# Graph attention with residual, then a layer-normalised top-two mixture of experts

A Trainium2 kernel in raw Bass, and a series of changes to it. Each change is traced through the code, then its result is given.

The kernel first folds the weight products on the tensor engine, then `project` runs over G = 8 groups of 512 rows to build split-fp16 keys, values and queries, the queries going to `q_dram`. The attention loop runs T = 32 row tiles in C = 8 column chunks: scores, adjacency product, threshold mask, softmax with its maximum, transposed probabilities and the product with `v`, ending in `x1_out`, which is stored to `x1_dram`. The expert phase loads each tile into `y_in`, normalises it, forms top-two gates and adds E = 8 gated expert products into `acc`. One region, `work`, is carved anew for each phase, and PSUM banks and two-slot buffers rotate by index. Each engine has its own queue, and hand-written semaphore counts order transfers, writes and reads, including many between instructions of one queue.

## The inputs

The reference program's inputs, by name, type and shape:

~~~text
x: float32 [4096, 512]
adj: float32 [4096, 4096]
L0_gnn_key: float32 [4096, 512]
L0_gnn_value: float32 [4096, 512]
L0_gnn_Wq: float32 [512, 512]
L0_gnn_bq: float32 [512]
L0_gnn_Wk: float32 [512, 512]
L0_gnn_bk: float32 [512]
L0_gnn_Wv: float32 [512, 512]
L0_gnn_bv: float32 [512]
L0_gnn_Wm: float32 [512, 512]
L0_gnn_bm: float32 [512]
L0_ffn_Wg: float32 [512, 8]
L0_ffn_bg: float32 [8]
L0_ffn_We: float32 [8, 512, 512]
L0_ffn_be: float32 [8, 512]
~~~

## The kernel

This version passes the check below.

~~~python
from contextlib import ExitStack
import concourse.bass as bass
from concourse import mybir
F32 = mybir.dt.float32
F16 = mybir.dt.float16
U32 = mybir.dt.uint32
ALU = mybir.AluOpType
ACT = mybir.ActivationFunctionType
AX_X = mybir.AxisListType.X
P = 128
NEG = -1e9
THRESHOLD = 1e-5
EPS = 1e-5
WS = 16.0
def graph_attention_moe_kernel(nc, x, adj, keyT, valueT, Wq, bq, Wk, bk, Wv, bv, WmT, bm, Wg, bg, WeT, be, out):
    N, D = x.shape
    E = WeT.shape[0]
    KC = D // P
    T = N // P
    GT = D // P
    G = T // GT
    GW = GT * P
    CW = 512
    C = N // CW
    MT = CW // P
    SS = WS * float(N) ** 0.5
    assert D == 512 and GW == 512 and SS == 1024.0
    ctx = ExitStack()
    with ctx:
        def sb(name, shape, dt):
            return ctx.enter_context(nc.sbuf_tensor(name, shape, dt))
        def sem(name):
            return ctx.enter_context(nc.semaphore(name))
        key_region = sb("key_region", [P, 2 * KC * N], F16)
        val_region = sb("val_region", [P, 2 * T * D], F16)
        work = sb("work", [P, 17408], F32)
        kT = key_region[:, :].rearrange("p (h k n) -> p h k n", h=2, k=KC)
        v = val_region[:, :].rearrange("p (h t d) -> p h t d", h=2, t=T)
        we = key_region[:, :].rearrange("p (h e k o) -> p h e k o", h=2, e=E, k=KC)
        raw = val_region[:, 0:8 * KC * D].bitcast(F32).rearrange("p (w k d) -> p w k d", w=4, k=KC)
        wq_raw, wk_raw, wv_raw, wmT_raw = (raw[:, i] for i in range(4))
        taken = [0]
        def carve(words):
            at = taken[0]
            taken[0] += words
            assert taken[0] <= 17408, taken
            return work[:, at:at + words]
        foldA = carve(KC * D).bitcast(F16).rearrange("p (h k d) -> p h k d", h=2, k=KC)
        foldV = carve(KC * D).bitcast(F16).rearrange("p (h k d) -> p h k d", h=2, k=KC)
        g_row = carve(D)
        key_in = carve(KC * GW).rearrange("p (k n) -> p k n", k=KC)
        val_in = carve(KC * GW).rearrange("p (k n) -> p k n", k=KC)
        x_in = carve(GT * D).rearrange("p (t d) -> p t d", t=GT)
        vT = carve(KC * GW).bitcast(F16).rearrange("p (h k n) -> p h k n", h=2, k=KC)
        xnT = carve(KC * GW).bitcast(F16).rearrange("p (h k n) -> p h k n", h=2, k=KC)
        q_out = carve(KC * GW).bitcast(F16).rearrange("p (t h k n) -> p t h k n", t=GT, h=2, k=KC)
        r_junk = carve(D)
        x_wide = [q_out.rearrange("p t h k n -> p (t h k n)").bitcast(F32)[:, i * D:(i + 1) * D]
                  .rearrange("p (k n) -> p k n", k=KC) for i in range(2)]
        taken[0] = 0
        w = carve(N)
        prob = carve(N)
        adj_in = carve(N).rearrange("p (c n) -> p c n", c=C)
        s_adj = carve(2 * CW).rearrange("p (b n) -> p b n", b=2)
        s_abs = carve(2 * CW).rearrange("p (b n) -> p b n", b=2)
        pT = carve(2 * MT * P).bitcast(F16).rearrange("p (b h m n) -> p b h m n", b=2, h=2, m=MT)
        q_in = carve(KC * P).bitcast(F16).rearrange("p (h k n) -> p h k n", h=2, k=KC)
        x_res = carve(D)
        x1_out = carve(D)
        taken[0] = 0
        we_in = carve(2 * KC * D).rearrange("p (b k o) -> p b k o", b=2, k=KC)
        y_in = carve(2 * D).rearrange("p (b d) -> p b d", b=2)
        yn = carve(D)
        ynT = carve(2 * KC * P).bitcast(F16).rearrange("p (b h k n) -> p b h k n", b=2, h=2, k=KC)
        ynT32 = carve(KC * P).rearrange("p (k n) -> p k n", k=KC)
        acc = carve(2 * D).rearrange("p (b d) -> p b d", b=2)
        ident = sb("ident", [P, P], F32)
        ones = sb("ones", [P, P], F32)
        neg_half = sb("neg_half", [P, GT], F32)
        c_row = sb("c_row", [P, D], F32)
        bq_col = sb("bq_col", [P, KC], F32)
        bk_col = sb("bk_col", [P, KC], F32)
        bv_col = sb("bv_col", [P, KC], F32)
        bm_row = sb("bm_row", [1, D], F32)
        bg_row = sb("bg_row", [1, E], F32)
        be_in = sb("be_in", [E, D], F32)
        wg = sb("wg", [P, KC, E], F32)
        u_col = sb("u_col", [P, KC], F32)
        c0 = sb("c0", [P, 1], F32)
        r_tmp = sb("r_tmp", [P, GT], F32)
        r_all = sb("r_all", [P, T], F32)
        r_cur = sb("r_cur", [P, 1], F32)
        stats = sb("stats", [P, GT, 6], F32)
        moments = sb("moments", [P, GT, 2], F32)
        var_eps = sb("var_eps", [P, GT], F32)
        rstd = sb("rstd", [P, GT], F32)
        max_part = sb("max_part", [P, C], F32)
        row_max = sb("row_max", [P, 1], F32)
        exp_bias = sb("exp_bias", [P, 1], F32)
        sum_part = sb("sum_part", [P, C], F32)
        row_sum = sb("row_sum", [P, 1], F32)
        row_sum_ws = sb("row_sum_ws", [P, 1], F32)
        inv_sum = sb("inv_sum", [P, 1], F32)
        iota_e = sb("iota_e", [P, E], F32)
        logits = sb("logits", [P, E], F32)
        top8 = sb("top8", [P, 8], F32)
        top_idx = sb("top_idx", [P, 8], U32)
        top_idx_f = sb("top_idx_f", [P, 8], F32)
        gap = sb("gap", [P, 1], F32)
        egap = sb("egap", [P, 1], F32)
        den = sb("den", [P, 1], F32)
        gate = sb("gate", [P, 2], F32)
        gate_1 = sb("gate_1", [P, E], F32)
        gate_2 = sb("gate_2", [P, E], F32)
        gates = sb("gates", [P, E], F32)
        gates_ws = sb("gates_ws", [P, 2, E], F32)
        gatesT = sb("gatesT", [E, P], F32)
        ps = ctx.enter_context(nc.psum_tensor("ps", [P, 8, 512], F32))
        tr_bank = lambda i: ps[:, i % 4, :]
        mm_bank = lambda i: ps[:, 4 + i % 4, :]
        s_bank = lambda c: ps[:, c % 2, :]
        pT_bank = lambda c: ps[:, 2 + c % 2, :]
        o_bank = ps[:, 4, :]
        y_bank = lambda e: ps[:, e % 4, :]
        ynT_bank = ps[:, 5, :]
        gate_bank = ps[:, 6, 0:E]
        gateT_bank = ps[0:E, 6, 128:256]
        bias_bank = ps[:, 7, :]
        q_dram = nc.dram_tensor("q_scratch", (T, P, 2 * KC * P), F16, kind="Internal").ap()
        x1_dram = nc.dram_tensor("x1_scratch", (T, P, D), F32, kind="Internal").ap()
        x_tiles = x.rearrange("(t p) d -> t p d", p=P)
        x_groups = x.rearrange("(t p) d -> p t d", p=P)
        keyT_v = keyT.rearrange("(k p) n -> p k n", p=P)
        valueT_v = valueT.rearrange("(k p) n -> p k n", p=P)
        adj_tiles = adj.rearrange("(t p) n -> t p n", p=P)
        out_tiles = out.rearrange("(t p) d -> t p d", p=P)
        weT_v = WeT.rearrange("e (k p) o -> e p k o", p=P)
        w_loaded = sem("w_loaded")
        b_loaded = sem("b_loaded")
        consts_ready = sem("consts_ready")
        ident_step = sem("ident_step")
        ones_ready = sem("ones_ready")
        wait_passed = sem("wait_passed")
        bias_cols_wide = sem("bias_cols_wide")
        fold_mm = sem("fold_mm")
        fold_hi = sem("fold_hi")
        fold_out = sem("fold_out")
        key_loaded = sem("key_loaded")
        key_hi = sem("key_hi")
        key_lo = sem("key_lo")
        val_loaded = sem("val_loaded")
        val_hi = sem("val_hi")
        val_lo = sem("val_lo")
        x_loaded = sem("x_loaded")
        stats_done = sem("stats_done")
        moments_done = sem("moments_done")
        var_done = sem("var_done")
        rstd_done = sem("rstd_done")
        xn_done = sem("xn_done")
        r_done = sem("r_done")
        r_kept = sem("r_kept")
        xnT_mm = sem("xnT_mm")
        xnT_hi = sem("xnT_hi")
        xnT_lo = sem("xnT_lo")
        proj_mm = sem("proj_mm")
        proj_hi = sem("proj_hi")
        proj_lo = sem("proj_lo")
        q_stored = sem("q_stored")
        q_loaded = sem("q_loaded")
        adj_loaded = [sem(f"adj_loaded{c}") for c in range(C)]
        xres_loaded = sem("xres_loaded")
        rcur_done = sem("rcur_done")
        s_mm = sem("s_mm")
        s_read = sem("s_read")
        abs_done = sem("abs_done")
        mask_done = sem("mask_done")
        w_done = sem("w_done")
        max_done = sem("max_done")
        bias_done = sem("bias_done")
        exp_done = sem("exp_done")
        pT_mm = sem("pT_mm")
        pT_hi = sem("pT_hi")
        pT_lo = sem("pT_lo")
        pv_mm = sem("pv_mm")
        sum_done = sem("sum_done")
        sum_ws_done = sem("sum_ws_done")
        inv_done = sem("inv_done")
        xc_done = sem("xc_done")
        x1_done = sem("x1_done")
        x1_stored = sem("x1_stored")
        we_loaded = [sem(f"we_loaded{b}") for b in range(2)]
        we_hi = sem("we_hi")
        we_lo = sem("we_lo")
        y_loaded = [sem(f"y_loaded{b}") for b in range(2)]
        ystats_done = sem("ystats_done")
        ymom_done = sem("ymom_done")
        yvar_done = sem("yvar_done")
        yrstd_done = sem("yrstd_done")
        yn_done = sem("yn_done")
        ynT_mm = sem("ynT_mm")
        ynT_act = sem("ynT_act")
        ynT_lo = sem("ynT_lo")
        gate_mm = sem("gate_mm")
        gate_step = sem("gate_step")
        egap_done = sem("egap_done")
        gates_done = sem("gates_done")
        gateT_mm = sem("gateT_mm")
        gateT_out = sem("gateT_out")
        bias_mm = sem("bias_mm")
        acc_start = sem("acc_start")
        y_mm = sem("y_mm")
        y_added = sem("y_added")
        out_stored = [sem(f"out_stored{b}") for b in range(2)]
        is0 = lambda g: isinstance(g, int) and g == 0
        isl = lambda g, n: isinstance(g, int) and g == n - 1
        block = ctx.enter_context(nc.Block())
        @block.sync
        def _(sp):
            with nc.allow_non_contiguous_dma(reason="small bias columns"):
                for col, src in ((bq_col, bq), (bk_col, bk), (bv_col, bv)):
                    sp.dma_start(col[:, :], src.rearrange("(k p) -> p k", p=P)).then_inc(b_loaded, 16)
                sp.dma_start(wg[:, :, :], Wg.rearrange("(k p) e -> p k e", p=P)).then_inc(b_loaded, 16)
            sp.dma_start(bm_row[:, :], bm.rearrange("(a d) -> a d", a=1)).then_inc(b_loaded, 16)
            sp.dma_start(bg_row[:, :], bg.rearrange("(a d) -> a d", a=1)).then_inc(b_loaded, 16)
            sp.dma_start(be_in[:, :], be).then_inc(b_loaded, 16)
            for dst, src in ((wq_raw, Wq), (wk_raw, Wk), (wv_raw, Wv), (wmT_raw, WmT)):
                sp.dma_start(dst, src.rearrange("(k p) d -> p k d", p=P)).then_inc(w_loaded, 16)
            def load_group(g):
                sp.dma_start(val_in, valueT_v[:, :, bass.ds(g * GW, GW)]).then_inc(val_loaded, 16)
                sp.dma_start(x_in, x_groups[:, bass.ds(g * GT, GT), :]).then_inc(x_loaded, 16)
                sp.dma_start(key_in, keyT_v[:, :, bass.ds(g * GW, GW)]).then_inc(key_loaded, 16)
            load_group(0)
            with sp.Fori(0, G - 1) as g:
                sp.wait_ge(val_lo, g + 1)
                sp.dma_start(val_in, valueT_v[:, :, bass.ds(g * GW + GW, GW)]).then_inc(val_loaded, 16)
                sp.wait_ge(xnT_mm, g * GT + GT)
                sp.wait_ge(r_done, g * GT + GT)
                sp.dma_start(x_in, x_groups[:, bass.ds(g * GT + GT, GT), :]).then_inc(x_loaded, 16)
                sp.wait_ge(key_lo, g + 1)
                sp.dma_start(key_in, keyT_v[:, :, bass.ds(g * GW + GW, GW)]).then_inc(key_loaded, 16)
                sp.wait_ge(proj_lo, g * 8 + 8)
                sp.dma_start(q_dram[bass.ds(g * GT, GT)].rearrange("t p f -> p t f"),
                             q_out.rearrange("p t h k n -> p t (h k n)")).then_inc(q_stored, 16)
            sp.wait_ge(proj_lo, G * 8)
            sp.dma_start(q_dram[T - GT:T].rearrange("t p f -> p t f"),
                         q_out.rearrange("p t h k n -> p t (h k n)")).then_inc(q_stored, 16)
            sp.wait_ge(r_kept, G)
            sp.wait_ge(proj_mm, G * 8)
            sp.wait_ge(q_stored, 16 * G)
            sp.dma_start(q_in, q_dram[0]).then_inc(q_loaded, 16)
            for c in range(C):
                sp.dma_start(adj_in[:, c, :], adj_tiles[0, :, c * CW:(c + 1) * CW]).then_inc(adj_loaded[c], 16)
            sp.dma_start(x_res, x_tiles[0]).then_inc(xres_loaded, 16)
            def residual_io(t):
                sp.wait_ge(x1_done, t + 1)
                sp.dma_start(x_res, x_tiles[t + 1]).then_inc(xres_loaded, 16)
                sp.dma_start(x1_dram[t], x1_out).then_inc(x1_stored, 16)
            def attend_io(t):
                for c in range(C):
                    sp.wait_ge(s_read, t * C - C + c + 1)
                    sp.dma_start(adj_in[:, c, :], adj_tiles[t, :, c * CW:(c + 1) * CW]).then_inc(adj_loaded[c], 16)
                sp.wait_ge(s_mm, t * C)
                sp.dma_start(q_in, q_dram[t]).then_inc(q_loaded, 16)
            attend_io(1)
            with sp.Fori(2, T) as t:
                attend_io(t)
                residual_io(t - 2)
            residual_io(T - 2)
            sp.wait_ge(exp_done, T * C)
            for e in range(2):
                sp.dma_start(we_in[:, e], weT_v[e]).then_inc(we_loaded[e], 16)
            sp.wait_ge(x1_done, T)
            sp.dma_start(x1_dram[T - 1], x1_out).then_inc(x1_stored, 16)
            sp.wait_ge(pT_mm, T * C)
            sp.wait_ge(x1_stored, 16 * T)
            for b in range(2):
                sp.dma_start(y_in[:, b], x1_dram[b]).then_inc(y_loaded[b], 16)
            for e in range(2, E):
                sp.wait_ge(we_lo, e - 1)
                sp.dma_start(we_in[:, e % 2], weT_v[e]).then_inc(we_loaded[e % 2], 16)
            def expert_io(t, b, last):
                if not last:
                    sp.wait_ge(acc_start, t + 1)
                    sp.dma_start(y_in[:, b], x1_dram[t + 2]).then_inc(y_loaded[b], 16)
                sp.wait_ge(y_added, t * E + E)
                sp.dma_start(out_tiles[t], acc[:, b]).then_inc(out_stored[b], 16)
            with sp.Fori(0, T // 2 - 1) as i:
                expert_io(i * 2, 0, False)
                expert_io(i * 2 + 1, 1, False)
            expert_io(T - 2, 0, True)
            expert_io(T - 1, 1, True)
            for b in range(2):
                sp.wait_ge(out_stored[b], 16 * (T // 2))
        @block.gpsimd
        def _(pool):
            nc.gpsimd.memset(ident[:, :], 0.0).then_inc(ident_step, 1)
            pool.wait_ge(ident_step, 1)
            nc.gpsimd.affine_select(out=ident[:, :], in_=ident[:, :], compare_op=ALU.not_equal, fill=1.0, base=0,
                                    pattern=[[-1, P]], channel_multiplier=1).then_inc(consts_ready, 1)
            for e in range(E):
                last = nc.gpsimd.memset(iota_e[:, e:e + 1], float(e))
            last.then_inc(consts_ready, 1)
            nc.gpsimd.memset(neg_half[:, :], -0.5).then_inc(ident_step, 1)
            pool.wait_ge(ident_step, 2)
            with pool.Fori(0, G) as g:
                pool.wait_ge(var_done, g + 1)
                nc.gpsimd.tensor_tensor(rstd[:, :], var_eps[:, :], neg_half[:, :], ALU.pow).then_inc(rstd_done, 1)
            with pool.Fori(0, T) as t:
                pool.wait_ge(yvar_done, t + 1)
                nc.gpsimd.tensor_tensor(rstd[:, 0:1], var_eps[:, 0:1], neg_half[:, 0:1], ALU.pow).then_inc(yrstd_done, 1)
        @block.scalar
        def _(act):
            for i in range(2 * KC):
                act.wait_ge(fold_mm, i + 1)
                dst = (foldA if i < KC else foldV)[:, 0, i % KC, :]
                nc.scalar.activation(dst, ps[:, i, :], ACT.Copy, scale=WS).then_inc(fold_hi, 1)
            def project(g):
                act.wait_ge(val_loaded, g * 16 + 16)
                if not is0(g):
                    act.wait_ge(proj_mm, g * 8)
                nc.scalar.activation(vT[:, 0], val_in, ACT.Copy).then_inc(val_hi, 1)
                for s in range(GT):
                    act.wait_ge(xnT_mm, g * GT + s + 1)
                    nc.scalar.activation(xnT[:, 0, :, s * P:(s + 1) * P],
                                         tr_bank(s).rearrange("p (k n) -> p k n", k=KC), ACT.Copy).then_inc(xnT_hi, 1)
                    act.wait_ge(proj_mm, g * 8 + s + 1)
                    nc.scalar.activation(v[:, 0, g * GT + s, :], mm_bank(s), ACT.Copy).then_inc(proj_hi, 1)
                act.wait_ge(key_loaded, g * 16 + 16)
                nc.scalar.activation(kT[:, 0, :, bass.ds(g * GW, GW)], key_in, ACT.Copy).then_inc(key_hi, 1)
                for j in range(KC):
                    act.wait_ge(proj_mm, g * 8 + 4 + j + 1)
                    if j == 0 and not is0(g):
                        act.wait_ge(q_stored, g * 16)
                    nc.scalar.activation(q_out[:, :, 0, j, :], mm_bank(j).rearrange("p (t n) -> p t n", t=GT),
                                         ACT.Identity, bias=u_col[:, j:j + 1]).then_inc(proj_hi, 1)
            act.wait_ge(fold_out, 2 * KC + 3)
            project(0)
            with act.Fori(1, G) as g:
                project(g)
            def absolute(t, c):
                act.wait_ge(s_read, t * C + c + 1)
                if not (is0(t) and c < 2):
                    act.wait_ge(w_done, t * C + c - 1)
                nc.scalar.activation(s_abs[:, c % 2, :], s_adj[:, c % 2, :], ACT.Abs).then_inc(abs_done, 1)
            def exponent(t, c):
                if c == 0:
                    act.wait_ge(bias_done, t + 1)
                if not is0(t):
                    act.wait_ge(pT_mm, t * C - C + c + 1)
                nc.scalar.activation(prob[:, c * CW:(c + 1) * CW], w[:, c * CW:(c + 1) * CW], ACT.Exp,
                                     bias=exp_bias[:, :], scale=1.0 / SS,
                                     accum_out=sum_part[:, c:c + 1]).then_inc(exp_done, 1)
            def high_half(t, c):
                act.wait_ge(pT_mm, t * C + c + 1)
                if not (is0(t) and c < 2):
                    act.wait_ge(pv_mm, t * C + c - 1)
                nc.scalar.activation(pT[:, c % 2, 0], pT_bank(c).rearrange("p (m n) -> p m n", m=MT),
                                     ACT.Copy).then_inc(pT_hi, 1)
            act.wait_ge(proj_lo, G * 8)
            act.wait_ge(q_stored, G * 16)
            for c in range(C):
                absolute(0, c)
            def attend(t):
                for c in range(4):
                    exponent(t - 1, c)
                absolute(t, 0)
                for c in range(4, 6):
                    exponent(t - 1, c)
                absolute(t, 1)
                for c in range(6, C):
                    exponent(t - 1, c)
                for c in range(C):
                    high_half(t - 1, c)
                    if c + 2 < C:
                        absolute(t, c + 2)
            attend(1)
            with act.Fori(2, T) as t:
                attend(t)
            for c in range(C):
                exponent(T - 1, c)
            for c in range(C):
                high_half(T - 1, c)
            def expert_hi(e):
                act.wait_ge(we_loaded[e % 2], 16 * (e // 2 + 1))
                nc.scalar.activation(we[:, 0, e], we_in[:, e % 2], ACT.Copy, scale=WS).then_inc(we_hi, 1)
            def prep(t, b):
                act.wait_ge(ynT_mm, t + 1)
                if not is0(t):
                    if not (isinstance(t, int) and t == 1):
                        act.wait_ge(y_mm, t * E - E)
                    act.wait_ge(gate_mm, t)
                src = ynT_bank.rearrange("p (k n) -> p k n", k=KC)
                nc.scalar.activation(ynT[:, b, 0], src, ACT.Copy)
                nc.scalar.activation(ynT32, src, ACT.Copy).then_inc(ynT_act, 1)
                act.wait_ge(gate_step, t * 8 + 5)
                nc.scalar.activation(egap[:, :], gap[:, :], ACT.Exp).then_inc(egap_done, 1)
                act.wait_ge(gateT_mm, t + 1)
                nc.scalar.activation(gatesT[:, :], gateT_bank, ACT.Copy).then_inc(gateT_out, 1)
            expert_hi(0)
            expert_hi(1)
            prep(0, 0)
            for e in range(2, E):
                expert_hi(e)
            prep(1, 1)
            with act.Fori(1, T // 2) as i:
                prep(i * 2, 0)
                prep(i * 2 + 1, 1)
        @block.vector
        def _(dve):
            def settle():
                dve.sem_inc(wait_passed, 1)
            nc.vector.memset(ones[:, :], 1.0).then_inc(ones_ready, 1)
            dve.wait_ge(ones_ready, 1)
            dve.wait_ge(b_loaded, 16 * 7)
            for i, col in ((0, bk_col), (1, bv_col)):
                for k in range(KC):
                    last = nc.vector.tensor_scalar(x_wide[i][:, k, :], ones[:, :], col[:, k:k + 1], None, ALU.mult)
            last.then_inc(bias_cols_wide, 1)
            for i in range(2 * KC):
                dve.wait_ge(fold_hi, i + 1)
                f = foldA if i < KC else foldV
                nc.vector.scalar_tensor_tensor(f[:, 1, i % KC, :], ps[:, i, :], WS, f[:, 0, i % KC, :],
                                               ALU.mult, ALU.subtract).then_inc(fold_out, 1)
            dve.wait_ge(fold_mm, 2 * KC + 1)
            nc.vector.tensor_scalar(g_row, ps[:, 0, :], WS, None, ALU.mult).then_inc(fold_out, 1)
            dve.wait_ge(fold_mm, 2 * KC + 2)
            nc.vector.tensor_copy(c_row[:, :], ps[:, 1, :]).then_inc(fold_out, 1)
            dve.wait_ge(fold_mm, 2 * KC + 3)
            nc.vector.tensor_scalar(u_col[:, :], ps[:, 2, 0:KC], WS, None, ALU.mult)
            nc.vector.tensor_scalar(c0[:, :], ps[:, 2, KC:KC + 1], WS, None, ALU.mult).then_inc(fold_out, 1)
            dve.wait_ge(fold_out, 2 * KC + 3)
            def project(g):
                dve.wait_ge(val_hi, g + 1)
                nc.vector.tensor_tensor(vT[:, 1], val_in, vT[:, 0], ALU.subtract).then_inc(val_lo, 1)
                dve.wait_ge(x_loaded, g * 16 + 16)
                for s in range(GT):
                    last = nc.vector.bn_stats(stats[:, s, :], x_in[:, s, :])
                last.then_inc(stats_done, 1)
                dve.wait_ge(stats_done, g + 1)
                settle()
                for s in range(GT):
                    last = nc.vector.bn_aggr(moments[:, s, :], stats[:, s, :])
                last.then_inc(moments_done, 1)
                dve.wait_ge(moments_done, g + 1)
                nc.vector.tensor_scalar(var_eps[:, :], moments[:, :, 1], EPS, None, ALU.add).then_inc(var_done, 1)
                dve.wait_ge(rstd_done, g + 1)
                for s in range(GT):
                    nc.vector.tensor_scalar(x_in[:, s, :], x_in[:, s, :], moments[:, s, 0:1], rstd[:, s:s + 1],
                                            ALU.subtract, ALU.mult).then_inc(xn_done, 1)
                for s in range(GT):
                    dve.wait_ge(xnT_hi, g * GT + s + 1)
                    nc.vector.tensor_tensor(xnT[:, 1, :, s * P:(s + 1) * P],
                                            tr_bank(s).rearrange("p (k n) -> p k n", k=KC),
                                            xnT[:, 0, :, s * P:(s + 1) * P], ALU.subtract).then_inc(xnT_lo, 1)
                    dve.wait_ge(proj_hi, g * 8 + s + 1)
                    nc.vector.tensor_tensor(v[:, 1, g * GT + s, :], mm_bank(s), v[:, 0, g * GT + s, :],
                                            ALU.subtract).then_inc(proj_lo, 1)
                for s in range(GT):
                    dve.wait_ge(xn_done, g * GT + s + 1)
                    if not (is0(g) and s == 0):
                        dve.wait_ge(r_done, g * GT + s)
                    settle()
                    nc.vector.tensor_tensor_reduce(out=r_junk, in0=x_in[:, s, :], in1=g_row, scale=1.0,
                                                   scalar=c0[:, :], op0=ALU.mult, op1=ALU.add,
                                                   accum_out=r_tmp[:, s:s + 1]).then_inc(r_done, 1)
                dve.wait_ge(key_hi, g + 1)
                nc.vector.tensor_tensor(kT[:, 1, :, bass.ds(g * GW, GW)], key_in, kT[:, 0, :, bass.ds(g * GW, GW)],
                                        ALU.subtract).then_inc(key_lo, 1)
                dve.wait_ge(r_done, g * GT + GT)
                nc.vector.tensor_copy(r_all[:, bass.ds(g * GT, GT)], r_tmp[:, :]).then_inc(r_kept, 1)
                for j in range(KC):
                    dve.wait_ge(proj_hi, g * 8 + 4 + j + 1)
                    nc.vector.scalar_tensor_tensor(q_out[:, :, 1, j, :],
                                                   mm_bank(j).rearrange("p (t n) -> p t n", t=GT),
                                                   u_col[:, j:j + 1], q_out[:, :, 0, j, :],
                                                   ALU.add, ALU.subtract).then_inc(proj_lo, 1)
            project(0)
            with dve.Fori(1, G) as g:
                project(g)
            dve.wait_ge(r_kept, G)
            dve.wait_ge(q_stored, G * 16)
            def row_consts(t):
                nc.vector.tensor_copy(r_cur[:, :], r_all[:, bass.ds(t, 1)]).then_inc(rcur_done, 1)
                dve.wait_ge(rcur_done, t + 1)
            def times_adj(t, c):
                dve.wait_ge(s_mm, t * C + c + 1)
                dve.wait_ge(adj_loaded[c], t * 16 + 16)
                nc.vector.scalar_tensor_tensor(s_adj[:, c % 2, :], s_bank(c), r_cur[:, :], adj_in[:, c, :],
                                               ALU.add, ALU.mult).then_inc(s_read, 1)
            def mask(t, c):
                dve.wait_ge(abs_done, t * C + c + 1)
                nc.vector.tensor_scalar(s_abs[:, c % 2, :], s_abs[:, c % 2, :], THRESHOLD * SS, NEG * SS,
                                        ALU.is_lt, ALU.mult).then_inc(mask_done, 1)
                dve.wait_ge(mask_done, t * C + c + 1)
                if not is0(t):
                    dve.wait_ge(exp_done, t * C - C + c + 1)
                settle()
                nc.vector.tensor_tensor_reduce(out=w[:, c * CW:(c + 1) * CW], in0=s_adj[:, c % 2, :],
                                               in1=s_abs[:, c % 2, :], scale=1.0, scalar=-3.0e38,
                                               op0=ALU.add, op1=ALU.max,
                                               accum_out=max_part[:, c:c + 1]).then_inc(w_done, 1)
            def softmax_bias(t):
                dve.wait_ge(w_done, t * C + C)
                nc.vector.reduce_max(row_max[:, :], max_part[:, :], AX_X).then_inc(max_done, 1)
                dve.wait_ge(max_done, t + 1)
                nc.vector.tensor_scalar(exp_bias[:, :], row_max[:, :], -1.0 / SS, None, ALU.mult).then_inc(bias_done, 1)
            def low_half(t, c):
                dve.wait_ge(pT_hi, t * C + c + 1)
                nc.vector.tensor_tensor(pT[:, c % 2, 1], pT_bank(c).rearrange("p (m n) -> p m n", m=MT),
                                        pT[:, c % 2, 0], ALU.subtract).then_inc(pT_lo, 1)
            def inverse_sum(t):
                dve.wait_ge(exp_done, t * C + C)
                nc.vector.reduce_sum(row_sum[:, :], sum_part[:, :], AX_X).then_inc(sum_done, 1)
                dve.wait_ge(sum_done, t + 1)
                nc.vector.tensor_scalar(row_sum_ws[:, :], row_sum[:, :], WS, None, ALU.mult).then_inc(sum_ws_done, 1)
                dve.wait_ge(sum_ws_done, t + 1)
                nc.vector.reciprocal(inv_sum[:, :], row_sum_ws[:, :]).then_inc(inv_done, 1)
                dve.wait_ge(xres_loaded, t * 16 + 16)
                nc.vector.tensor_tensor(x_res, x_res, c_row[:, :], ALU.add).then_inc(xc_done, 1)
            def residual(t):
                dve.wait_ge(xc_done, t + 1)
                dve.wait_ge(inv_done, t + 1)
                dve.wait_ge(pv_mm, t * C + C)
                if not is0(t):
                    dve.wait_ge(x1_stored, t * 16)
                nc.vector.scalar_tensor_tensor(x1_out, o_bank, inv_sum[:, :], x_res, ALU.mult,
                                               ALU.add).then_inc(x1_done, 1)
            row_consts(0)
            for c in range(C):
                times_adj(0, c)
                mask(0, c)
            softmax_bias(0)
            def attend(t):
                row_consts(t)
                times_adj(t, 0)
                times_adj(t, 1)
                for c in range(C):
                    if c == 0:
                        mask(t, 0)
                    elif c + 1 < C:
                        mask(t, c + 1)
                    if c == 2:
                        inverse_sum(t - 1)
                    if c == C - 2:
                        softmax_bias(t)
                    low_half(t - 1, c)
                    if c == 0:
                        mask(t, 1)
                    if c + 2 < C:
                        times_adj(t, c + 2)
                residual(t - 1)
            attend(1)
            with dve.Fori(2, T) as t:
                attend(t)
            inverse_sum(T - 1)
            for c in range(C):
                low_half(T - 1, c)
            residual(T - 1)
            def expert_lo(e):
                dve.wait_ge(we_hi, e + 1)
                nc.vector.scalar_tensor_tensor(we[:, 1, e].rearrange("p k o -> p (k o)"),
                                               we_in[:, e % 2].rearrange("p k o -> p (k o)"), WS,
                                               we[:, 0, e].rearrange("p k o -> p (k o)"),
                                               ALU.mult, ALU.subtract).then_inc(we_lo, 1)
            def prep_norm(t, b, n):
                dve.wait_ge(y_loaded[b], n * 16 + 16)
                nc.vector.bn_stats(stats[:, 0, :], y_in[:, b]).then_inc(ystats_done, 1)
                dve.wait_ge(ystats_done, t + 1)
                settle()
                nc.vector.bn_aggr(moments[:, 0, :], stats[:, 0, :]).then_inc(ymom_done, 1)
                dve.wait_ge(ymom_done, t + 1)
                nc.vector.tensor_scalar(var_eps[:, 0:1], moments[:, 0, 1:2], EPS, None, ALU.add).then_inc(yvar_done, 1)
                dve.wait_ge(yrstd_done, t + 1)
                if not is0(t):
                    dve.wait_ge(ynT_mm, t)
                nc.vector.tensor_scalar(yn, y_in[:, b], moments[:, 0, 0:1], rstd[:, 0:1],
                                        ALU.subtract, ALU.mult).then_inc(yn_done, 1)
            def prep_split(t, b):
                dve.wait_ge(ynT_act, t + 1)
                nc.vector.tensor_tensor(ynT[:, b, 1], ynT_bank.rearrange("p (k n) -> p k n", k=KC), ynT[:, b, 0],
                                        ALU.subtract).then_inc(ynT_lo, 1)
            def prep_gates(t, b):
                n = [0]
                def step(ins):
                    n[0] += 1
                    ins.then_inc(gate_step, 1)
                    dve.wait_ge(gate_step, t * 8 + n[0])
                dve.wait_ge(gate_mm, t + 1)
                step(nc.vector.tensor_copy(logits[:, :], gate_bank))
                settle()
                step(nc.vector.max(top8[:, :], logits[:, :]))
                settle()
                step(nc.vector.max_index(top_idx[:, :], top8[:, :], logits[:, :]))
                step(nc.vector.tensor_copy(top_idx_f[:, :], top_idx[:, :]))
                step(nc.vector.tensor_tensor(gap[:, :], top8[:, 1:2], top8[:, 0:1], ALU.subtract))
                dve.wait_ge(egap_done, t + 1)
                step(nc.vector.tensor_scalar(den[:, :], egap[:, :], 1.0, None, ALU.add))
                step(nc.vector.reciprocal(gate[:, 0:1], den[:, :]))
                step(nc.vector.tensor_tensor(gate[:, 1:2], gate[:, 0:1], egap[:, :], ALU.mult))
                nc.vector.tensor_scalar(gate_1[:, :], iota_e[:, :], top_idx_f[:, 0:1], gate[:, 0:1],
                                        ALU.is_equal, ALU.mult)
                nc.vector.tensor_scalar(gate_2[:, :], iota_e[:, :], top_idx_f[:, 1:2], gate[:, 1:2],
                                        ALU.is_equal, ALU.mult).then_inc(gates_done, 1)
                dve.wait_ge(gates_done, t * 3 + 1)
                nc.vector.tensor_tensor(gates[:, :], gate_1[:, :], gate_2[:, :], ALU.add).then_inc(gates_done, 1)
                dve.wait_ge(gates_done, t * 3 + 2)
                nc.vector.tensor_scalar(gates_ws[:, b], gates[:, :], 1.0 / WS, None, ALU.mult).then_inc(gates_done, 1)
            def start_acc(t, b, n):
                dve.wait_ge(bias_mm, t + 1)
                dve.wait_ge(gates_done, t * 3 + 3)
                if not (isinstance(n, int) and n == 0):
                    dve.wait_ge(out_stored[b], n * 16)
                nc.vector.tensor_tensor(acc[:, b], bias_bank, y_in[:, b], ALU.add).then_inc(acc_start, 1)
                dve.wait_ge(acc_start, t + 1)
            def add_expert(t, b, e):
                dve.wait_ge(y_mm, t * E + e + 1)
                if not (is0(t) and e == 0):
                    dve.wait_ge(y_added, t * E + e)
                nc.vector.scalar_tensor_tensor(acc[:, b], y_bank(e), gates_ws[:, b, e:e + 1], acc[:, b],
                                               ALU.mult, ALU.add).then_inc(y_added, 1)
            def experts(t, b, n, last):
                start_acc(t, b, n)
                for e in range(E):
                    if is0(t) and e + 2 < E:
                        expert_lo(e + 2)
                    add_expert(t, b, e)
                    if not last:
                        nb = n + b
                        if e == 1:
                            prep_norm(t + 1, 1 - b, nb)
                        if e == 3:
                            prep_split(t + 1, 1 - b)
                        if e == 4:
                            prep_gates(t + 1, 1 - b)
            expert_lo(0)
            expert_lo(1)
            prep_norm(0, 0, 0)
            prep_split(0, 0)
            prep_gates(0, 0)
            experts(0, 0, 0, False)
            experts(1, 1, 0, False)
            with dve.Fori(1, T // 2 - 1) as i:
                experts(i * 2, 0, i, False)
                experts(i * 2 + 1, 1, i, False)
            experts(T - 2, 0, T // 2 - 1, False)
            experts(T - 1, 1, T // 2 - 1, True)
        @block.tensor
        def _(pe):
            def product(bank, pairs):
                n = len(pairs)
                for k, (st, mv) in enumerate(pairs):
                    nc.tensor.matmul(bank, st[0], mv[0], start=(k == 0), stop=False)
                    nc.tensor.matmul(bank, st[0], mv[1], start=False, stop=False)
                    last = nc.tensor.matmul(bank, st[1], mv[0], start=False, stop=(k == n - 1))
                return last
            def exact(bank, pairs):
                n = len(pairs)
                for k, (st, mv) in enumerate(pairs):
                    last = nc.tensor.matmul(bank, st, mv, start=(k == 0), stop=(k == n - 1))
                return last
            pe.wait_ge(w_loaded, 64)
            for i in range(KC):
                exact(ps[:, i, :], [(wq_raw[:, o, i * P:(i + 1) * P], wk_raw[:, o, :])
                                    for o in range(KC)]).then_inc(fold_mm, 1)
            for i in range(KC):
                exact(ps[:, KC + i, :], [(wv_raw[:, o, i * P:(i + 1) * P], wmT_raw[:, o, :])
                                         for o in range(KC)]).then_inc(fold_mm, 1)
            pe.wait_ge(bias_cols_wide, 1)
            pe.wait_ge(fold_out, 1)
            exact(ps[:, 0, :], [(x_wide[0][:, o, :], wq_raw[:, o, :]) for o in range(KC)]).then_inc(fold_mm, 1)
            pe.wait_ge(fold_out, 2)
            exact(ps[:, 1, :], [(x_wide[1][:, o, :], wmT_raw[:, o, :]) for o in range(KC)]
                  + [(ones[0:1, :], bm_row[:, :])]).then_inc(fold_mm, 1)
            pe.wait_ge(fold_out, 3)
            for j in range(KC):
                exact(ps[:, 2, j:j + 1], [(wk_raw[:, o, j * P:(j + 1) * P], bq_col[:, o:o + 1]) for o in range(KC)])
            exact(ps[:, 2, KC:KC + 1], [(x_wide[0][:, o, :], bq_col[:, o:o + 1])
                                        for o in range(KC)]).then_inc(fold_mm, 1)
            pe.wait_ge(fold_out, 2 * KC + 3)
            pe.wait_ge(consts_ready, 2)
            def project(g):
                def turn(s):
                    pe.wait_ge(xn_done, g * GT + s + 1)
                    if not is0(g):
                        pe.wait_ge(xnT_lo, g * GT + s - 3)
                    for k in range(KC):
                        last = nc.tensor.transpose(tr_bank(s)[:, k * P:(k + 1) * P],
                                                   x_in[:, s, k * P:(k + 1) * P], ident[:, :])
                    last.then_inc(xnT_mm, 1)
                for s in range(GT):
                    if s == 0:
                        pe.wait_ge(val_lo, g + 1)
                    if not is0(g):
                        pe.wait_ge(proj_lo, g * 8 - 4 + s + 1)
                    product(mm_bank(s), [((vT[:, 0, k, s * P:(s + 1) * P], vT[:, 1, k, s * P:(s + 1) * P]),
                                          (foldV[:, 0, k, :], foldV[:, 1, k, :])) for k in range(KC)]
                            ).then_inc(proj_mm, 1)
                    turn(s)
                for j in range(KC):
                    if j == 0:
                        pe.wait_ge(xnT_lo, g * GT + GT)
                    pe.wait_ge(proj_lo, g * 8 + j + 1)
                    product(mm_bank(j), [((foldA[:, 0, k, j * P:(j + 1) * P], foldA[:, 1, k, j * P:(j + 1) * P]),
                                          (xnT[:, 0, k, :], xnT[:, 1, k, :])) for k in range(KC)]
                            ).then_inc(proj_mm, 1)
            project(0)
            with pe.Fori(1, G) as g:
                project(g)
            pe.wait_ge(key_lo, G)
            pe.wait_ge(proj_lo, G * 8)
            pe.wait_ge(xnT_lo, G * GT)
            def scores(t, c):
                if c == 0:
                    pe.wait_ge(q_loaded, t * 16 + 16)
                if not (is0(t) and c < 2):
                    pe.wait_ge(s_read, t * C + c - 1)
                product(s_bank(c), [((q_in[:, 0, k, :], q_in[:, 1, k, :]),
                                     (kT[:, 0, k, c * CW:(c + 1) * CW], kT[:, 1, k, c * CW:(c + 1) * CW]))
                                    for k in range(KC)]).then_inc(s_mm, 1)
            def turn_probs(t, c):
                pe.wait_ge(exp_done, t * C + c + 1)
                if not (is0(t) and c < 2):
                    pe.wait_ge(pT_lo, t * C + c - 1)
                for m in range(MT):
                    at = c * CW + m * P
                    last = nc.tensor.transpose(pT_bank(c)[:, m * P:(m + 1) * P], prob[:, at:at + P], ident[:, :])
                last.then_inc(pT_mm, 1)
            def times_values(t, c):
                pe.wait_ge(pT_lo, t * C + c + 1)
                if c == 0 and not is0(t):
                    pe.wait_ge(x1_done, t)
                for m in range(MT):
                    st = (pT[:, c % 2, 0, m, :], pT[:, c % 2, 1, m, :])
                    mv = (v[:, 0, c * MT + m, :], v[:, 1, c * MT + m, :])
                    first, final = c == 0 and m == 0, c == C - 1 and m == MT - 1
                    nc.tensor.matmul(o_bank, st[0], mv[0], start=first, stop=False)
                    nc.tensor.matmul(o_bank, st[0], mv[1], start=False, stop=False)
                    last = nc.tensor.matmul(o_bank, st[1], mv[0], start=False, stop=final)
                last.then_inc(pv_mm, 1)
            def attend(t):
                scores(t, 0)
                scores(t, 1)
                for c in range(C):
                    turn_probs(t - 1, c)
                    if c + 2 < C:
                        scores(t, c + 2)
                    if c >= 1:
                        times_values(t - 1, c - 1)
                times_values(t - 1, C - 1)
            for c in range(C):
                scores(0, c)
            attend(1)
            with pe.Fori(2, T) as t:
                attend(t)
            for c in range(C):
                turn_probs(T - 1, c)
                if c >= 1:
                    times_values(T - 1, c - 1)
            times_values(T - 1, C - 1)
            def prep_turn(t):
                pe.wait_ge(yn_done, t + 1)
                if not is0(t):
                    pe.wait_ge(ynT_lo, t)
                for k in range(KC):
                    last = nc.tensor.transpose(ynT_bank[:, k * P:(k + 1) * P], yn[:, k * P:(k + 1) * P], ident[:, :])
                last.then_inc(ynT_mm, 1)
            def prep_gate(t):
                pe.wait_ge(ynT_act, t + 1)
                if not is0(t):
                    pe.wait_ge(gateT_out, t)
                exact(gate_bank, [(ynT32[:, k, :], wg[:, k, :]) for k in range(KC)]
                      + [(ones[0:1, :], bg_row[:, :])]).then_inc(gate_mm, 1)
            def prep_gateT(t):
                pe.wait_ge(gates_done, t * 3 + 3)
                nc.tensor.transpose(gateT_bank, gates[:, :], ident[:, :]).then_inc(gateT_mm, 1)
            def prep_bias(t):
                pe.wait_ge(gateT_out, t + 1)
                if not is0(t):
                    pe.wait_ge(acc_start, t)
                nc.tensor.matmul(bias_bank, gatesT[:, :], be_in[:, :], start=True, stop=True).then_inc(bias_mm, 1)
            def experts(t, b, last):
                for e in range(E):
                    if is0(t):
                        pe.wait_ge(we_lo, e + 1)
                    if e == 0:
                        pe.wait_ge(ynT_lo, t + 1)
                    if not (is0(t) and e < 4):
                        pe.wait_ge(y_added, t * E + e - 3)
                    product(y_bank(e), [((ynT[:, b, 0, k, :], ynT[:, b, 1, k, :]),
                                         (we[:, 0, e, k, :], we[:, 1, e, k, :])) for k in range(KC)]
                            ).then_inc(y_mm, 1)
                    if not last:
                        if e == 2:
                            prep_turn(t + 1)
                        if e == 4:
                            prep_gate(t + 1)
                        if e == 6:
                            prep_gateT(t + 1)
                        if e == 7:
                            prep_bias(t + 1)
            prep_turn(0)
            prep_gate(0)
            prep_gateT(0)
            prep_bias(0)
            experts(0, 0, False)
            experts(1, 1, False)
            with pe.Fori(1, T // 2 - 1) as i:
                experts(i * 2, 0, False)
                experts(i * 2 + 1, 1, False)
            experts(T - 2, 0, False)
            experts(T - 1, 1, True)
def kernel(x, adj, L0_gnn_key, L0_gnn_value, L0_gnn_Wq, L0_gnn_bq, L0_gnn_Wk, L0_gnn_bk, L0_gnn_Wv, L0_gnn_bv,
           L0_gnn_Wm, L0_gnn_bm, L0_ffn_Wg, L0_ffn_bg, L0_ffn_We, L0_ffn_be):
    import numpy as np
    import concourse.bacc as bacc
    from concourse.bass_utils import run_bass_kernel_spmd
    nc = bacc.Bacc("TRN2", target_bir_lowering=False, num_devices=1)
    laid_out = {
        "x": x, "adj": adj,
        "keyT": np.asarray(L0_gnn_key).T, "valueT": np.asarray(L0_gnn_value).T,
        "Wq": L0_gnn_Wq, "bq": L0_gnn_bq, "Wk": L0_gnn_Wk, "bk": L0_gnn_bk, "Wv": L0_gnn_Wv, "bv": L0_gnn_bv,
        "WmT": np.asarray(L0_gnn_Wm).T, "bm": L0_gnn_bm,
        "Wg": L0_ffn_Wg, "bg": L0_ffn_bg,
        "WeT": np.asarray(L0_ffn_We).transpose(0, 2, 1), "be": L0_ffn_be,
    }
    arrays, args = {}, []
    for name, a in laid_out.items():
        a = np.ascontiguousarray(a)
        arrays[f"in_{name}"] = a
        args.append(nc.dram_tensor(f"in_{name}", a.shape, mybir.dt.from_np(a.dtype), kind="ExternalInput").ap())
    result = nc.dram_tensor("out_0", tuple(x.shape), mybir.dt.float32, kind="ExternalOutput").ap()
    graph_attention_moe_kernel(nc, *args, result)
    r = run_bass_kernel_spmd(nc, [arrays], core_ids=[0])
    return r.results[0]["out_0"]
~~~

## The check

Each version is built for the chip and then run in the instruction-level simulator with its race detector on. The run must end, and the outputs must be finite and agree with the reference within bounds. A version can fail by a data race (a PSUM bank conflict among them), a semaphore race, a deadlock, NaN or inf, wrong values, a read of memory that it has not written, or a refusal by the build. The simulator fills memory that was never written with NaN and refuses most reads of bytes that still belong to an earlier tile.

## Change 1, to the kernel above

~~~diff
--- before.py
+++ after.py
@@ -251,27 +251,24 @@
             for c in range(C):
                 sp.dma_start(adj_in[:, c, :], adj_tiles[0, :, c * CW:(c + 1) * CW]).then_inc(adj_loaded[c], 16)
             sp.dma_start(x_res, x_tiles[0]).then_inc(xres_loaded, 16)
-            def residual_io(t):
-                sp.wait_ge(x1_done, t + 1)
-                sp.dma_start(x_res, x_tiles[t + 1]).then_inc(xres_loaded, 16)
-                sp.dma_start(x1_dram[t], x1_out).then_inc(x1_stored, 16)
-            def attend_io(t):
-                for c in range(C):
-                    sp.wait_ge(s_read, t * C - C + c + 1)
-                    sp.dma_start(adj_in[:, c, :], adj_tiles[t, :, c * CW:(c + 1) * CW]).then_inc(adj_loaded[c], 16)
-                sp.wait_ge(s_mm, t * C)
-                sp.dma_start(q_in, q_dram[t]).then_inc(q_loaded, 16)
-            attend_io(1)
-            with sp.Fori(2, T) as t:
-                attend_io(t)
-                residual_io(t - 2)
-            residual_io(T - 2)
+            def attend_io(t, last):
+                if not last:
+                    for c in range(C):
+                        sp.wait_ge(s_read, t * C - C + c + 1)
+                        sp.dma_start(adj_in[:, c, :], adj_tiles[t, :, c * CW:(c + 1) * CW]).then_inc(adj_loaded[c], 16)
+                    sp.wait_ge(s_mm, t * C)
+                    sp.dma_start(q_in, q_dram[t]).then_inc(q_loaded, 16)
+                sp.wait_ge(x1_done, t)
+                if not last:
+                    sp.dma_start(x_res, x_tiles[t]).then_inc(xres_loaded, 16)
+                sp.dma_start(x1_dram[t - 1], x1_out).then_inc(x1_stored, 16)
+            with sp.Fori(1, T) as t:
+                attend_io(t, False)
             sp.wait_ge(exp_done, T * C)
+            sp.wait_ge(pT_mm, T * C)
             for e in range(2):
                 sp.dma_start(we_in[:, e], weT_v[e]).then_inc(we_loaded[e], 16)
-            sp.wait_ge(x1_done, T)
-            sp.dma_start(x1_dram[T - 1], x1_out).then_inc(x1_stored, 16)
-            sp.wait_ge(pT_mm, T * C)
+            attend_io(T, True)
             sp.wait_ge(x1_stored, 16 * T)
             for b in range(2):
                 sp.dma_start(y_in[:, b], x1_dram[b]).then_inc(y_loaded[b], 16)
~~~

The change folds `residual_io` into `attend_io`, so one loop from 1 to T issues the `adj_in`, `q_in`, `x_res` and `x1_out` transfers of a step in turn, and it moves the `pT_mm` wait ahead of the `we_in` loads. Two things are to be checked: whether every `x1_done` wait can be met by transfers already issued, and whether `x_res` and `x1_out` are reused only after their last access.

With N = 4096 there are T = 32 steps and C = 8 chunks. Before `sp.wait_ge(x1_done, t)` in trip t, `sp` has issued the eight `adj_in` chunks and the `q_in` of tile t; `x_res` of tile t - 1 went out one trip earlier, or ahead of the loop for t = 1. `residual(t - 1)` raises `x1_done` to t from the vector queue's `attend(t)`, which consumes those tiles and awaits `x1_stored` at 16(t - 1), the stores of trips 1 to t - 1. Each wait can be met. After the loop, `exp_done` and `pT_mm` at 256 and `x1_done` at 32 draw on 32 `x_res` loads and 31 stores, all issued by trip 31.

`residual(t - 1)` is the last reader of `x_res` for its tile, and its completion increments `x1_done`, so the load of tile t follows that read. The same count holds the store until `x1_out` is written. The next writer, `residual(t)`, stands behind `dve.wait_ge(x1_stored, t * 16)`, which counts that store. Both buffers are held through their last access.

Verdict: it passes the check.

Result: the version passed the check.

## Change 2, on top of change 1

~~~diff
--- before.py
+++ after.py
@@ -139,8 +139,6 @@
         b_loaded = sem("b_loaded")
         consts_ready = sem("consts_ready")
         ident_step = sem("ident_step")
-        ones_ready = sem("ones_ready")
-        wait_passed = sem("wait_passed")
         bias_cols_wide = sem("bias_cols_wide")
         fold_mm = sem("fold_mm")
         fold_hi = sem("fold_hi")
@@ -270,21 +268,20 @@
                 sp.dma_start(we_in[:, e], weT_v[e]).then_inc(we_loaded[e], 16)
             attend_io(T, True)
             sp.wait_ge(x1_stored, 16 * T)
-            for b in range(2):
-                sp.dma_start(y_in[:, b], x1_dram[b]).then_inc(y_loaded[b], 16)
+            sp.dma_start(y_in[:, 0], x1_dram[0]).then_inc(y_loaded[0], 16)
             for e in range(2, E):
                 sp.wait_ge(we_lo, e - 1)
                 sp.dma_start(we_in[:, e % 2], weT_v[e]).then_inc(we_loaded[e % 2], 16)
             def expert_io(t, b, last):
                 if not last:
                     sp.wait_ge(acc_start, t + 1)
-                    sp.dma_start(y_in[:, b], x1_dram[t + 2]).then_inc(y_loaded[b], 16)
+                    sp.dma_start(y_in[:, 1 - b], x1_dram[t + 1]).then_inc(y_loaded[1 - b], 16)
                 sp.wait_ge(y_added, t * E + E)
                 sp.dma_start(out_tiles[t], acc[:, b]).then_inc(out_stored[b], 16)
             with sp.Fori(0, T // 2 - 1) as i:
                 expert_io(i * 2, 0, False)
                 expert_io(i * 2 + 1, 1, False)
-            expert_io(T - 2, 0, True)
+            expert_io(T - 2, 0, False)
             expert_io(T - 1, 1, True)
             for b in range(2):
                 sp.wait_ge(out_stored[b], 16 * (T // 2))
@@ -405,9 +402,9 @@
         @block.vector
         def _(dve):
             def settle():
-                dve.sem_inc(wait_passed, 1)
-            nc.vector.memset(ones[:, :], 1.0).then_inc(ones_ready, 1)
-            dve.wait_ge(ones_ready, 1)
+                dve.wait_ge(consts_ready, 2)
+            nc.vector.memset(ones[:, :], 1.0).then_inc(ident_step, 3)
+            dve.wait_ge(ident_step, 5)
             dve.wait_ge(b_loaded, 16 * 7)
             for i, col in ((0, bk_col), (1, bv_col)):
                 for k in range(KC):
@@ -454,9 +451,6 @@
                                             ALU.subtract).then_inc(proj_lo, 1)
                 for s in range(GT):
                     dve.wait_ge(xn_done, g * GT + s + 1)
-                    if not (is0(g) and s == 0):
-                        dve.wait_ge(r_done, g * GT + s)
-                    settle()
                     nc.vector.tensor_tensor_reduce(out=r_junk, in0=x_in[:, s, :], in1=g_row, scale=1.0,
                                                    scalar=c0[:, :], op0=ALU.mult, op1=ALU.add,
                                                    accum_out=r_tmp[:, s:s + 1]).then_inc(r_done, 1)
~~~

The change drops `ones_ready` and `wait_passed` in favour of `ident_step` and `consts_ready`, loads `y_in` one tile ahead, and removes the `r_done` waits between reductions in `project`. Two things are to be checked: whether `ident_step` reaches 1 on the `pool` queue only after the `ident` memset, and whether `sp` can reach the load of `y_in[:, 1]` before `prep_norm(1, 1, 0)` must have it.

On `pool`, the memset of `ident` adds 1, `pool.wait_ge(ident_step, 1)` follows, and `affine_select` then reads `ident`. The vector queue opens with the memset of `ones`, which has no wait ahead of it and now adds 3 to the same semaphore. If that lands first the count is 3, and the wait for 1 passes with the `ident` memset unfinished. Two unordered writers can satisfy it: a semaphore race. The vector wait for 5 is sound, since 1 + 1 + 3 needs all three memsets.

To load `y_in[:, 1]`, `sp` must first pass `sp.wait_ge(we_lo, e - 1)` for e = 2 to 7. The vector queue reaches `prep_norm(1, 1, 0)` after `expert_lo` 0 to 3, with `we_lo` at 4. At e = 6 `sp` awaits 5, `expert_lo(4)` stands behind `prep_norm`, and `prep_norm` awaits `sp`: a deadlock. The dropped `r_done` waits also leave the `r_junk` writes unordered. Both come later, because `project` on the tensor queue starts behind `consts_ready` at 2, which `affine_select` feeds.

Verdict: it fails with a semaphore race.

Result: the version failed with a semaphore race.

~~~text
SemaphoreRace: Pool (I-286) waits for semaphore $103 ident_step >= 1, which can be met by Pool (I-282) (incremented it to 1) and also by DVE (I-787) (incremented it to 4): on hardware the wait may pass after either.
~~~

## Change 3, on top of change 1

~~~diff
--- before.py
+++ after.py
@@ -406,8 +406,8 @@
         def _(dve):
             def settle():
                 dve.sem_inc(wait_passed, 1)
-            nc.vector.memset(ones[:, :], 1.0).then_inc(ones_ready, 1)
-            dve.wait_ge(ones_ready, 1)
+            nc.vector.memset(ones[:, :], 1.0).then_inc(ident_step, 3)
+            dve.wait_ge(ident_step, 5)
             dve.wait_ge(b_loaded, 16 * 7)
             for i, col in ((0, bk_col), (1, bv_col)):
                 for k in range(KC):
~~~

The change lets the memset of `ones` add 3 to `ident_step`, which `pool` also increments, and has the vector queue wait for 5 there in place of `ones_ready`. Two things are to be checked: whether the `pool` waits for 1 and 2 on `ident_step` still imply that its own memsets have finished, and whether a count of 5 implies that `ones` is written before it is read.

The `pool` queue clears `ident` with an increment of 1, waits for 1, runs `affine_select` on `ident` in place, and later fills `neg_half` with another increment of 1 and waits for 2. The memset of `ones` is the vector queue's first instruction, has no wait ahead of it, and now adds 3 to the same semaphore. If it finishes first the count is 3, and `pool.wait_ge(ident_step, 1)` passes before the `ident` memset has finished; the wait for 2 passes likewise without `neg_half`. A count of 1 has two unordered sources and no longer stands for `ident`, which is a semaphore race.

The Trainium skill's GPSIMD page reports stale reads where a different core wrote the partitions. Here core k serves the same 16 partitions in the memset and in `affine_select`, so what is broken is the meaning of the count, which the check enforces.

The increments are 1, 1 and 3, a total of 5. `dve.wait_ge(ident_step, 5)` therefore needs all three memsets, and `ones` is written before the `x_wide` products read it. That place holds.

Verdict: it fails with a semaphore race.

Result: the version failed with a semaphore race.

~~~text
SemaphoreRace: Pool (I-291) waits for semaphore $103 ident_step >= 1, which can be met by Pool (I-287) (incremented it to 1) and also by DVE (I-792) (incremented it to 4): on hardware the wait may pass after either.
~~~
